# A change to a kernel

A Trainium2 kernel in raw Bass. Each change is traced through the code before it is run; then its result is given, and at the end why.

## The inputs

From the reference program:

~~~python
kernel_name = 'mk_decoder_postln_d2_seqx_r8_9ce74a'
~~~

The reference program's inputs, by name, type and shape:

~~~text
x: float32 [128, 64, 128]
ctx_1024: float32 [128, 64, 128]
itok_SxS2_0_2016: int32 [64, 64]
fside_BxSxS2_0: float32 [128, 64, 64]
mask_BxSxS2_ff0: float32 [128, 64, 64]
L0_attn_Wqkv_w: float32 [384, 128]
L0_attn_Wqkv_b: float32 [384]
L0_attn_conv_w: float32 [128, 128, 3]
L0_attn_conv_b: float32 [128]
L0_attn_out_w: float32 [128, 128]
L0_attn_out_b: float32 [128]
L0_xattn_igate_w: float32 [8, 384]
L0_xattn_igate_b: float32 [8]
L0_xattn_fgate_w: float32 [8, 384]
L0_xattn_fgate_b: float32 [8]
L0_xattn_rpe: float32 [2017, 128]
L0_xattn_ln_w: float32 [128]
L0_xattn_ln_b: float32 [128]
L0_ffn_ln1_g: float32 [128]
L0_ffn_ln1_b: float32 [128]
L0_ffn_Wqkv: float32 [128, 384]
L0_ffn_Wproj: float32 [128, 128]
L0_ffn_ln2_g: float32 [128]
L0_ffn_ln2_b: float32 [128]
L0_ffn_Wgate: float32 [128, 8]
L0_ffn_W1: float32 [8, 128, 512]
L0_ffn_b1: float32 [8, 512]
L0_ffn_W2: float32 [8, 512, 128]
L0_ffn_b2: float32 [8, 128]
L1_attn_wq: float32 [128, 128]
L1_attn_wk: float32 [128, 32]
L1_attn_wv: float32 [128, 32]
L1_attn_wo: float32 [128, 128]
L1_xattn_Wq: float32 [128, 128]
L1_xattn_bq: float32 [128]
L1_xattn_Wk: float32 [128, 128]
L1_xattn_bk: float32 [128]
L1_xattn_Wv: float32 [128, 128]
L1_xattn_bv: float32 [128]
L1_xattn_Wo: float32 [128, 128]
L1_xattn_bo: float32 [128]
L1_ffn_Wr: float32 [128, 16]
L1_ffn_br: float32 [16]
L1_ffn_W1: float32 [16, 128, 128]
L1_ffn_b1: float32 [16, 128]
L1_ffn_g1: float32 [16, 128]
L1_ffn_be1: float32 [16, 128]
L1_ffn_W2: float32 [16, 128, 128]
L1_ffn_b2: float32 [16, 128]
~~~

## The kernel

This version passes the check below. Parts that the changes do not touch are left out, as marked.

~~~python
from contextlib import ExitStack
from typing import NamedTuple
import numpy as np
import concourse.bass as bass
from concourse import mybir
F32 = mybir.dt.float32
BF16 = mybir.dt.bfloat16
I32 = mybir.dt.int32
U32 = mybir.dt.uint32
ACT = mybir.ActivationFunctionType
ALU = mybir.AluOpType
AX = mybir.AxisListType.X
P = 128
S = 64
D = 128
NB = P // S
H = 16
HD = D // H
MH = 8
MD = D // MH
NR = 2
V = 4
U = 2
CREDIT = 2
UN = 4
E0, F0 = 8, 4
E1 = 16
# ... lines 28 to 31 left out
SCALE = HD ** -0.5
# ... lines 33 to 62 left out
    at, out = 0, {}
# ... lines 64 to 67 left out
def build(nc, T, out):
    B = T["x"].shape[0]
    NT = B * S // P
# ... lines 71 to 73 left out
    with ExitStack() as ctx:
# ... lines 75 to 90 left out
        ident, ident16, causal16 = const("ident"), const16("ident16"), const16("causal16")
        scores_ps = ps("scores_ps", [P, U, NR, 512])
        turned_ps = ps("turned_ps", [P, 2, 512])
        heads_ps = ps("heads_ps", [P, 512])
        desk_ps = ps("desk_ps", [P, 512])
# ... lines 96 to 98 left out
        def both(name, n, dt=F32):
# ... lines 100 to 103 left out
        k_raw, q_ring = sb("k_raw", [P, P]), sb("q_ring", [P, U, P])
        x_T, q_T, o_T, ctx_o, y = both("x_T", P), both("q_T", P), both("o_T", P), both("ctx_o", D), both("y", D)
        turned, probs = both("turned", H * S), both("probs", H * S)
        k_bd, v_bd = both("k_bd", H // NR * P), both("v_bd", 8 * NB * 2 * (HD + 1))
        row_max, recip = both("row_max", H), both("recip", H)
# ... lines 109 to 128 left out
        k_ring = k_bd + [shared[:, 1024 * k:1024 * k + 1024] for k in range(2)]
# ... lines 130 to 134 left out
        c_in, c_two, hop_in = both("c_in", D), both("c_two", NB * D), both("hop_in", MH * S)
        c_T = both("c_T", P)
# ... lines 137 to 149 left out
        b_sum, xn, r4 = both("b_sum", D), both("xn", D), both("r4", D)
        h_T = both("h_T", P)
        rope_c, rope_s, rope_k = both("rope_c", 2 * P), both("rope_s", 2 * P), both("rope_k", P)
# ... lines 153 to 181 left out
        l_w = sb("l_w", [P, 6, D])
        c_w = sb("c_w", [P, 4, D])
        c_col, c_row = sb("c_col", [P, 4]), sb("c_row", [P, D])
        rt_w, rt_row = sb("rt_w", [P, E1]), sb("rt_row", [P, E1])
        got, got_at, got_w = both("got", 2 * D), both("got_at", 2, U32), both("got_w", 2)
        fm_in, fm = both("fm_in", 2 * S), both("fm", S)
        x5, x6 = both("x5", D), both("x6", D)
        x4, x5b = ([g_diag[u][:, D * k:D * k + D] for k in range(UN)] for u in range(U))
        x5_T, b_v = h_T, [a[:, 0:8 * NB * 2 * (HD + 1)] for a in decay]
        x6_T, b_q, b_k = ([hop_in[u][:, P * k:P * k + P] for u in range(U)] for k in range(3))
        part_sum, x4_raw, a_sum = h_mid, z, y
# ... lines 193 to 197 left out
        logits1 = sb("logits1", [P, NT, E1])
# ... lines 199 to 204 left out
        zeroed = sem("constants_set")
# ... lines 206 to 213 left out
        q1_copied, k_staged, v_copied = (sem(k) for k in ("q1_copied", "k_staged", "v_copied"))
# ... lines 215 to 225 left out
        c_loaded = [sem(f"c_loaded{u}") for u in range(U)]
# ... lines 227 to 237 left out
        got_loaded, x6_stored = ([sem(f"{k}{u}") for u in range(U)] for k in ("got_loaded", "x6_stored"))
# ... lines 239 to 253 left out
        class Signal(NamedTuple):
# ... lines 255 to 257 left out
            def of(self, n, k=None):
                k = self.per if k is None else k
                if isinstance(n, int) and not 0 <= n < NT:
                    return self.sem, self.start + (0 if n < 0 else self.per * NT)
                return self.sem, self.start + self.per * n + k
# ... lines 263 to 271 left out
        def attention(a, tiles, shift_start, shift_per):
            return Attention(Signal(sc_ready[a], tiles), Signal(sub_ready[a], shift_start, shift_per), Signal(exp_ready[a], 2 * tiles, 2),
                             Signal(tr_ready[a], 2 * tiles, 2), Signal(tr_copied[a], 2 * tiles, 2), Signal(pv_ready[a], tiles),
                             Signal(ctx_ready[a], 2 * tiles, 2), Signal(ct_ready[a], tiles))
        def first(name, per=1):
            return Signal(sem(name), 0, per)
        def again(signal, per=1):
            return Signal(signal.sem, signal.start + signal.per * NT, per)
        xc_turned, xc_copied, xb_added, gates_ready, gated, block_done, soft_done, csum_ready, g_spread, gm_ready = (
            first(k) for k in ("xc_turned", "xc_copied", "xb_added", "gates_ready", "gated", "block_done", "soft_done", "csum_ready",
                               "g_spread", "gm_ready"))
        m_spread, m_scored, m_v_ready, m_turned, m_copied, m_weighed = (
            first(k) for k in ("m_spread", "m_scored", "m_v_ready", "m_turned", "m_copied", "m_weighed"))
        m_shift, decayed, mixed, h_squared, m_rstd = (
            first("m_shift", 5), first("decayed", 2), first("mixed", 19), first("h_squared"), first("m_rstd", 4))
        xn_turned, xn_copied, f_roped, f_rotated, f_added, f_spread, f_values, f_v_copied = (
            first(k, 2 if k == "f_added" else 1) for k in ("xn_turned", "xn_copied", "f_roped", "f_rotated", "f_added", "f_spread",
                                                          "f_values", "f_v_copied"))
        f_o_copied, f_out, f_norm, f_rstd, r4_added, h_turned, h_copied, f_logits, f_logits_copied = (
            first(k, 5 if k == "f_norm" else 1) for k in ("f_o_copied", "f_out", "f_norm", "f_rstd", "r4_added", "h_turned", "h_copied",
                                                         "f_logits", "f_logits_copied"))
        a3 = attention(1, NT, 4 * NT, 4)
        x4_turned, x5_turned, x6_turned, c_turned = again(xc_turned), Signal(conv_ready, NT), again(gates_ready), again(csum_ready)
        x4_copied, x5_copied, x6_copied, c_copied = again(xc_copied), Signal(q2_copied, NT), again(m_v_ready), again(m_copied)
        a_roped, a_values, b_values = again(f_roped), Signal(val_ready, NT), again(f_values)
        a_v_copied, b_v_copied = Signal(v_copied, NT), again(f_v_copied)
        b_keys, b_k_copied, b_query, b_q_copied = again(m_scored), Signal(k_staged, NT), again(m_turned), Signal(q1_copied, NT)
        logits_ready, logits_copied = again(f_logits), again(f_logits_copied)
        out_ready = [again(m_weighed), again(f_out)]
        o_copied = [Signal(pad_copied, NT), Signal(oT_copied, NT)]
        norms = [again(mixed, 7), again(m_shift, 5), again(f_norm, 5)]
# ... lines 303 to 309 stand in the diff
        rows0, rows1 = dram("rows0", [NSLOT0, D]), dram("rows1", [NSLOT1, D])
        moe0, moe1 = dram("moe0", [NSLOT0, D]), dram("moe1", [NSLOT1, D])
        c_flat = T["ctx_1024"].rearrange("b s d -> (b s) d")
        x1 = dram("x1", [B * S, D])
# ... lines 314 to 353 left out
        def tile_rows(a, n):
            return a[bass.ds(n * P, P), :]
        W_READY = 5
        PUT_LOADS = 16 * NT // U // PUT
        X4_LOADS, SIDE_LOADS = RING + PUT_LOADS + 16 * NT, RING + PUT_LOADS + 24 * NT
        def live(n):
            return not isinstance(n, int) or 0 <= n < NT
        def after(eng, *signals):
            counts = [n if isinstance(n, int) else eng.to_reg(n) for _, n in signals]
            for (signal, _), n in zip(signals, counts):
                if not isinstance(n, int) or n > 0:
                    eng.wait_ge(signal, n)
# ... lines 366 to 389 left out
        def _(sp):
# ... lines 391 to 487 left out
            def load_slots(q, u):
                sp.wait_ge(s["e_turned"], q + 1)
                sp.dma_start(e_in[u], in0[bass.ds(q, 1)].rearrange("q p n -> p (q n)")).then_inc(e_in_loaded[u], 16)
            def store_slots(q, u):
                sp.wait_ge(s["e_out_done"], q + 3)
                sp.dma_start(out0[bass.ds(q, 1)].rearrange("q p n -> p (q n)"), e_out[u]).then_inc(e_stored[u], 16)
# ... lines 494 to 504 left out
            for u in range(U):
                sp.sem_inc(x6_stored[u], 16)
            fs_flat = T["fside_BxSxS2_0"].rearrange("b s t -> (b s) t")
            mask_flat = T["mask_BxSxS2_ff0"].rearrange("b s t -> (b s) t")
            def load_x4(n, u):
                after(sp, norms[0].of(n - 2, 2))
                sp.dma_start(x_in[u], tile_rows(r4_dram, n)).then_inc(in_loaded[u], 16)
            def load_side(n, u):
                after(sp, c_turned.of(n - 2), fm_added.of(n - 2))
                sp.dma_start(c_in[u], tile_rows(c_flat, n)).then_inc(c_loaded[u], 16)
                sp.dma_start(fm_in[u][:, 0:S], tile_rows(fs_flat, n)).then_inc(c_loaded[u], 16)
# ... lines 516 to 528 stand in the diff
            for u in range(U):
                sp.sem_inc(o_stored[u], 16)
                sp.sem_inc(z_stored[u], 16)
            load_puts(PAIRS // PUT, x6_dram)
            def load6(q, w):
                sp.wait_ge(s["o_turned"], q + 1)
                sp.dma_start(o_in[w].rearrange("p (i d) -> p i d", i=2),
                             rows1[bass.ds(q * 2 * P, 2 * P), :].rearrange("(i p) d -> p i d", p=P))\
# ... lines 537 to 550 left out
            def load7(t, u):
                sp.wait_ge(s["c1_done"], t + u + 1)
                sp.dma_start(x_in[u], tile_rows(x6_dram, t + u)).then_inc(z_loaded[u], 16)
            def store7(t, u):
                sp.wait_ge(s["ln_done"], LAST_LN + t + u + 3)
                sp.dma_start(tile_rows(out.rearrange("b s d -> (b s) d"), t + u), x_out[u]).then_inc(z_stored[u], 16)
# ... lines 557 to 568 left out
        def _(pe):
# ... lines 570 to 639 left out
            def period(i, j):
# ... lines 641 to 659 left out
                if live(i - 2):
                    pe.wait_ge(oT_copied, i - 1)
                    pe.matmul(heads_of[1][:, 256:384], o_T[1], a_w[:, 6, :], start=True, stop=True,
                              skip_group_check=True).then_inc(s["out_done"], 1)
# ... lines 664 to 683 left out
            with pe.Fori(0, S // U) as r:
                v = U * r
                for u in range(U):
                    pe.wait_ge(hx_loaded[u], 8 * v + 16)
                    pe.wait_ge(desk_empty, HOP_DESK + v + u + 1)
                    pe.transpose(desk_ps[:, 0:B], hx_in[u][0:B], ident[0:B, 0:B]).then_inc(desk_full, 1)
                    keep_busy(SPARE_HOPS)
                for u in range(U):
# ... lines 692 to 697 left out
                    for g in range(NR):
                        last = pe.matmul(scores_ps[0:B, u, g, 0:4 * S], hx_T[u][64 * g:64 * g + 64, 0:B],
                                         hop_bd[u][64 * g:64 * g + 64, :], start=True, stop=True,
                                         skip_group_check=True)
                    last.then_inc(s["hop_done"], 1)
# ... lines 703 to 721 stand in the diff
                after(pe, at.exped.of(n, g + 1))
                for k in range(4):
                    hp = 4 * g + k
                    last = pe.transpose(scores_ps[:, a, g, P * k:P * k + P], probs[a][:, P * hp:P * hp + P], ident)
                last.then_inc(at.turned.sem, 1)
            def weigh5(at, a, v):
                for hp in range(8):
                    for b in range(NB):
                        last = pe.matmul(heads_of[a][S * b:S * b + S, 18 * hp:18 * hp + 18],
                                         turned[a][:, P * hp + S * b:P * hp + S * b + S],
                                         v[:, 36 * hp + 18 * b:36 * hp + 18 * b + 18], start=True, stop=True,
                                         skip_group_check=True)
                last.then_inc(at.weighed.sem, 1)
            def turn_ctx5(at, a, n):
                after(pe, at.ctx.of(n))
                pe.transpose(heads_of[a][:, 384:512], ctx_o[a], ident).then_inc(at.ctx_turned.sem, 1)
            def values5(src_T, w, at):
                wv = w.rearrange("p (g h c) -> p h g c", g=8, h=2)
                for b in range(NB):
                    for par in range(2):
                        last = pe.matmul(desk_ps[S * par:S * par + S, at + S * b:at + S * b + S], src_T[:, S * b:S * b + S],
                                         wv[:, par], start=True, stop=True, skip_group_check=True)
                return last
            mix_ps = heads_of[0]
            def period(i, j):
# ... lines 747 to 764 left out
                if live(i - 1):
                    after(pe, mixed.of(i - 1), f_logits_copied.of(i - 5), f_v_copied.of(i - 2))
                    pe.transpose(desk_ps[:, 0:P], xn[1 - u], ident).then_inc(xn_turned.sem, 1)
                if live(i - 3):
                    turn_ctx5(a3, 1, i - 3)
                if live(i + 7):
# ... lines 771 to 773 left out
                    pe.transpose(mix_ps[:, P:2 * P], c_in[1 - u], ident).then_inc(xc_turned.sem, 1)
# ... lines 775 to 781 left out
                if live(i - 1):
                    after(pe, xn_copied.of(i - 1), m_shift.of(i + 1, 2), f_rotated.of(i - 2))
                    for k in range(4):
                        last = pe.matmul(heads_ps[:, P * k:P * k + P], f_w[:, k, :], h_T[1 - u], start=True, stop=True,
                                         skip_group_check=True)
                    last.then_inc(f_roped.sem, 1)
                    values5(h_T[1 - u], f_w[:, 4, :], 0).then_inc(f_values.sem, 1)
                if live(i + 7):
                    after(pe, xc_copied.of(i + 7))
                    for k, src in enumerate((xT_ring, cT_ring, cT_ring)):
                        last = pe.matmul(mix_ps[:, 0:16], src[(j + 7) % 8], g_w[:, k, :], start=(k == 0), stop=(k == 2),
                                         skip_group_check=True)
                    last.then_inc(gates_ready.sem, 1)
                if live(i - 4):
                    after(pe, f_norm.of(i - 4), f_v_copied.of(i - 1), f_logits_copied.of(i - 5))
                    pe.transpose(desk_ps[:, 0:P], x_out[u], ident).then_inc(h_turned.sem, 1)
# ... lines 798 to 800 left out
                if live(i + 1):
                    after(pe, m_shift.of(i + 1))
                    for k in range(4):
                        last = pe.transpose(scores_ps[:, 0, 0, P * k:P * k + P], probs[0][:, P * k:P * k + P], ident)
                    last.then_inc(m_turned.sem, 1)
                if live(i - 4):
                    after(pe, h_copied.of(i - 4))
# ... lines 808 to 815 stand in the diff
                    for g in range(4):
                        for b in range(NB):
                            at = g * 4 * (MD + 1) + b * 2 * (MD + 1)
                            last = pe.matmul(mix_ps[S * b:S * b + S, 2 * (MD + 1) * g:2 * (MD + 1) * (g + 1)],
                                             turned[0][:, P * g + S * b:P * g + S * b + S],
                                             m_vbd[1 - u][:, at:at + 2 * (MD + 1)], start=True, stop=True,
                                             skip_group_check=True)
# ... lines 823 to 835 left out
            with pe.Fori(0, E0 // 2) as r:
                for i in range(2 * GE):
# ... lines 838 to 850 left out
                    bank = (heads_ps, desk_ps)[u]
                    for f in range(F0):
                        pe.wait_ge(gelu_done, F0 * q + f + 1 + F0)
                        for j in range(J):
                            last = pe.matmul(bank[:, P * j:P * j + P], e_mid[u][:, f, P * j:P * j + P],
                                             e_w2[w][:, f, :], start=(f == 0 and j == 0),
                                             stop=(f == F0 - 1 and j == J - 1), skip_group_check=True)
# ... lines 858 to 861 left out
            def project5(a, n, w):
                after(pe, o_copied[a].of(n))
                pe.matmul(heads_of[a][:, 256:384], o_T[a], w, start=True, stop=True, skip_group_check=True)\
# ... lines 865 to 933 stand in the diff
            def experts_of(q):
                return [pe.value_load(expert_of[0:1, bass.ds(2 * q + i, 1)], min_val=0, max_val=E1 - 1) for i in range(2)]
            def cols(i):
# ... lines 937 to 942 left out
            def layer(q, w, bank, src, weights, biases, waits, done):
# ... lines 944 to 969 left out
        def _(act):
# ... lines 971 to 974 left out
            act.wait_ge(zeroed, U + 1)
# ... lines 976 to 1042 left out
            def exp5(at, a, n, g, scale):
                after(act, at.shift.of(n, at.shift.per // 2 * (g + 1)))
                half = probs[a][:, 512 * g:512 * g + 512]
                act.activation(half, half, ACT.Exp, scale=scale).then_inc(at.exped.sem, 1)
            def copy5(at, a, n, g):
                after(act, at.turned.of(n, g + 1))
                act.activation(turned[a][:, 512 * g:512 * g + 512], scores_ps[:, a, g, :], ACT.Identity)\
                   .then_inc(at.copied.sem, 1)
            def copy_values5(dst, at):
                vv = dst.rearrange("p (g b h c) -> p g b h c", g=8, b=NB, h=2)
                src = desk_ps[:, at:at + P].rearrange("p (b g c) -> p g b c", b=NB, g=8)
                for par in range(2):
                    rows = slice(S * par, S * par + S)
                    last = act.activation(vv[rows, :, :, par, 0:HD], src[rows], ACT.Identity)
                return last
            def period(i, j):
# ... lines 1059 to 1087 left out
                if live(i + 1):
# ... lines 1089 to 1091 left out
                    act.activation(floor[1 - u], cmax[1 - u], ACT.Exp, scale=-1.0).then_inc(decayed.sem, 1)
                if live(i - 1):
                    after(act, f_values.of(i - 1))
                    copy_values5(v_bd[1 - u], 0).then_inc(f_v_copied.sem, 1)
# ... lines 1096 to 1099 left out
                if j4 == 1 and live(i + 3):
# ... lines 1101 to 1103 left out
                    act.activation(soft4[:], exp_abs4[:], ACT.Ln, bias=1.0).then_inc(soft_done.sem, 2)
                if live(i + 1):
                    after(act, m_turned.of(i + 1), m_weighed.of(i))
                    act.activation(turned[0][:, 0:512], scores_ps[:, 0, 0, :], ACT.Identity).then_inc(m_copied.sem, 1)
# ... lines 1108 to 1117 left out
            with act.Fori(0, E0 // 2) as r:
                for i in range(2 * GE):
# ... lines 1120 to 1122 left out
                    for f in range(F0):
                        act.wait_ge(up_done, F0 * q + f + 1)
                        act.activation(e_mid[u][:, f, :], scores_ps[:, f // 2, f % 2, 0:GS], ACT.Gelu,
                                       bias=e_b1[w][:, f:f + 1]).then_inc(gelu_done, 1)
            act.wait_ge(late, 16 * len(late_loads))
            act.wait_ge(w_ready, W_READY + 2)
# ... lines 1129 to 1185 stand in the diff
            def period(i, j, live_pair):
                w = j % 2
                if live_pair(i):
                    experts = [act.value_load(expert_of[0:1, bass.ds(2 * i + k, 1)], min_val=0, max_val=E1 - 1)
                               for k in range(2)]
                    after(act, (s["o_down"], i + 1), (s["o_hturned"], i + 3))
                    for k, e in enumerate(experts):
                        cols = slice(P * k, P * k + P)
                        last = act.activation(o_g_T[w][:, cols], scores_ps[:, w, 1, cols], ACT.Gelu,
                                              scale=o_g[:, bass.ds(e, 1)], bias=o_b[:, bass.ds(e, 1)])
# ... lines 1196 to 1198 left out
        def _(dve):
# ... lines 1200 to 1288 left out
            def stats5(sig, at, k, n, u, src):
                after(dve, sig.of(n, at))
                dve.bn_stats(n_stat[:, k, u, :], src).then_inc(sig.sem, 1)
                after(dve, (w_turned, 1), sig.of(n, at + 1))
                dve.bn_aggr(n_mv[:, k, u, :], n_stat[:, k, u, :]).then_inc(sig.sem, 1)
                after(dve, sig.of(n, at + 2))
                dve.tensor_scalar(n_veps[:, k, u, :], n_mv[:, k, u, 1:2], EPS_LN, None, ALU.add).then_inc(sig.sem, 1)
            def apply5(sig, k, u, dst, src, *waits):
                after(dve, *waits)
                dve.tensor_scalar(dst, src, n_mv[:, k, u, 0:1], n_rstd[:, k, u, :], ALU.subtract, ALU.mult)\
                   .then_inc(sig.sem, 1)
            def divide5(at, a, n):
                after(dve, at.weighed.of(n))
                hv = heads_of[a][:, 0:144].rearrange("p (g c) -> p g c", g=H)
                dve.reciprocal(recip[a], hv[:, :, HD]).then_inc(at.ctx.sem, 1)
                after(dve, at.ctx.of(n, 1))
                dve.tensor_tensor(ctx_o[a].rearrange("p (g c) -> p g c", g=H), hv[:, :, 0:HD],
                                  recip[a].unsqueeze(2).broadcast_to([P, H, HD]), ALU.mult).then_inc(at.ctx.sem, 1)
            def shift5(at, a, n, g):
                sc = scores_ps[:, a, g, :].rearrange("p (h t) -> p h t", t=S)
                best = row_max[a][:, 8 * g:8 * g + 8]
                dve.tensor_reduce(best, sc, AX, ALU.max).then_inc(at.shift.sem, 1)
                after(dve, at.shift.of(n, 2 * g + 1))
                dve.tensor_tensor(probs[a][:, 512 * g:512 * g + 512].rearrange("p (h t) -> p h t", t=S), sc,
                                  best.unsqueeze(2).broadcast_to([P, 8, S]), ALU.subtract).then_inc(at.shift.sem, 1)
            def rope5(sig, u):
                qk = heads_ps[:].rearrange("p (g r n) -> p r g n", g=2, n=P)
                for k, (dst, table) in enumerate(((rope_c, "cos"), (rope_s, "sin"))):
                    last = dve.tensor_tensor(dst[u].rearrange("p (g n) -> p g n", g=2), qk[:, k],
                                             const(table).unsqueeze(1).broadcast_to([P, 2, P]), ALU.mult)
                last.then_inc(sig.sem, 1)
# ... lines 1320 to 1541 left out
            def combine(n, u, rows, count, loads, dst):
                dve.wait_ge(count, loads)
                dve.wait_ge(s["weights_got"], n + 2)
                dve.scalar_tensor_tensor(y[u], rows[:, 0:D], got_w[u][:, 0:1], x_in[u], ALU.mult, ALU.add)\
                   .then_inc(s["c1_done"], 1)
                dve.wait_ge(s["c1_done"], n + 2)
                dve.scalar_tensor_tensor(dst[u], rows[:, D:2 * D], got_w[u][:, 1:2], y[u], ALU.mult, ALU.add)\
                   .then_inc(s["c2_done"], 1)
# ... lines 1550 to 1565 stand in the diff
                dve.scalar_tensor_tensor(part_sum[u], got[u][:, 0:D], got_w[u][:, 0:1], x_in[u], ALU.mult, ALU.add)\
                   .then_inc(norms[0].sem, 1)
                after(dve, norms[0].of(n, 2))
                dve.scalar_tensor_tensor(x4_raw[u], got[u][:, D:2 * D], got_w[u][:, 1:2], part_sum[u], ALU.mult, ALU.add)\
# ... lines 1570 to 1608 stand in the diff
            route(2, E1, logits1, False)
            dve.sem_inc(routed, 1)
            def cols(i):
                return slice(P * i, P * i + P)
            def period(i, j, live_pair):
# ... lines 1614 to 1617 left out
                if live_pair(i - 2):
                    after(dve, (s["o_down"], i + 1), (o_stored[w], 8 * (i - 2 - w) + 16))
                    dve.tensor_copy(o_out[w], (heads_ps, desk_ps)[w][:, 0:2 * P]).then_inc(s["o_out_done"], 1)
# ... lines 1621 to 1656 left out
        def _(pool):
# ... lines 1658 to 1698 left out
            def rstd5(sig, k, u):
                pool.tensor_tensor(n_rstd[:, k, u, :], n_veps[:, k, u, :], minus_half[:, 0:1], ALU.pow).then_inc(sig.sem, 1)
            def spread5(dst, src, table):
                heads = dst.shape[1] // P
                return pool.tensor_tensor(dst.rearrange("p (h t) -> p h t", t=P), src.unsqueeze(1).broadcast_to([P, heads, P]),
                                          const(table).unsqueeze(2).broadcast_to([P, heads, P]), ALU.mult)
# ... lines 1705 to 1723 left out
                    spread5(k_ring[2 + 1 - u], rope_k[1 - u], "head16").then_inc(f_spread.sem, 1)
# ... lines 1725 to 1777 left out
            last.then_inc(zeroed, 1)
            pool.wait_ge(zeroed, U + 2)
            for u in range(U):
                pool.wait_ge(e_stored[u], 16 * GE * E0 // 2 + 16)
            def get5(n, u):
                after(pool, norms[0].of(n - 2, 3))
                pool.tensor_copy(got_at[u], slot_get[:, :, bass.ds(n, 1)].rearrange("p k t -> p (k t)"))\
                    .then_inc(s["got_ready"], 1)
                after(pool, (routed, 1), (s["got_ready"], CREDIT + n + 1))
                for k in range(2):
                    pool.indirect_dma_start(out=got[u][:, D * k:D * k + D], out_offset=None, in_=moe0,
                                            in_offset=bass.IndirectOffsetOnAxis(ap=got_at[u][:, k:k + 1], axis=0))\
# ... lines 1790 to 1821 stand in the diff
            def period(i, j, live_pair):
                w = j % 2
                if live_pair(i + 1):
# ... lines 1825 to 1865 left out
~~~

## The check

Each version is built for the chip and then run in the instruction-level simulator with its race detector on. The run must end, and the outputs must be finite and agree with the reference within bounds. A version can fail by a data race, a semaphore race, a deadlock, NaN or inf, wrong values, a read of memory that it has not written, or a refusal by the build. The simulator fills memory that was never written with NaN and refuses most reads of bytes that still belong to an earlier tile. The race detector takes semaphore waits and drains, with what follows from them, as order. Queue order serves between TensorE's matmuls and transposes, except in the row-tile case below; on another engine it does not order a compute instruction's write after an earlier compute instruction's read, whatever the distance. It also counts as data races, when nothing orders them, two engines on one PSUM bank and 32-partition quadrant, reads included; two matmuls from different row tiles of one tiling mode into one bank and quadrant; and two Pool instructions in which different Q7 cores both read or both write the same 16 partitions, the cores being counted from each operand's start partition. A wait on an engine's compute instruction covers its earlier compute instructions. Most reads of SBUF or PSUM bytes last written under another tensor's name are refused, padding included.

## Change 1, to the kernel above

~~~diff
--- before.py
+++ after.py
@@ -303,7 +303,7 @@
         norm_rstd = [again(m_rstd), again(f_rstd), again(r4_added)]
         rotated, rope_added, a_spread, b_spread = again(f_rotated), again(f_added, 2), again(m_spread), again(f_spread)
         fm_added, x5b_added = again(g_spread), again(xb_added)
-        a5 = [attention(0, NT, 4 * NT, 4), attention(1, 2 * NT, 8 * NT, 6)]
+        a5 = [attention(0, NT, 4 * NT, 4), attention(1, 2 * NT, 8 * NT, 4)]
         hop_dram = dram("hop_dram", [B * S, MH * S])
         xn_dram, r4_dram = dram("xn_dram", [B * S, D]), dram("r4_dram", [B * S, D])
         x6_dram = dram("x6_dram", [B * S, D])
@@ -516,13 +516,13 @@
                 sp.dma_start(fm_in[u][:, S:2 * S], tile_rows(mask_flat, n)).then_inc(c_loaded[u], 16)
             def period(i, j):
                 u = j % U
-                if live(i - 4):
-                    after(sp, norms[2].of(i - 4))
-                    sp.dma_start(tile_rows(x6_dram, i - 4), x6[u]).then_inc(x6_stored[u], 16)
                 if live(i + 4):
                     load_x4(i + 4, u)
-                if live(i):
-                    load_side(i, u)
+                if live(i + 2):
+                    load_side(i + 2, u)
+                if live(i - 2):
+                    after(sp, norms[2].of(i - 2))
+                    sp.dma_start(tile_rows(x6_dram, i - 2), x6[u]).then_inc(x6_stored[u], 16)
             periods(sp, period, -4)
             for u in range(U):
                 sp.wait_ge(x6_stored[u], 16 * (NT // U) + 16)
@@ -703,19 +703,21 @@
             pe.wait_ge(desk_empty, HOP_DESK + S + 1)
             pe.wait_ge(s["hop_out0"], S + CREDIT)
             pe.wait_ge(s["hop_out1"], S + CREDIT)
-            def masks(a, bank):
-                pe.matmul(bank, ident16, causal16.unsqueeze(1).broadcast_to([P, 8, S]), start=True, stop=False,
-                          skip_group_check=True)
-            def scores5(at, a, q, keys, causal):
-                if causal:
-                    for g in range(NR):
-                        masks(a, scores_ps[:, a, g, :])
+            def causal5(a):
+                for g in range(NR):
+                    pe.matmul(scores_ps[:, a, g, :], ident16, causal16.unsqueeze(1).broadcast_to([P, 8, S]),
+                              start=True, stop=False, skip_group_check=True)
+            def bias5(a, bias):
+                for g in range(NR):
+                    pe.matmul(scores_ps[:, a, g, :], ident, bias.unsqueeze(1).broadcast_to([P, 8, S]),
+                              start=True, stop=False, skip_group_check=True)
+            def scores5(at, a, q, keys):
                 by_pair = keys.rearrange("p (h t) -> p h t", t=P)
                 for g in range(NR):
                     rows = slice(64 * g, 64 * g + 64)
                     for b in range(NB):
                         last = pe.matmul(scores_ps[S * b:S * b + S, a, g, :], q[rows, S * b:S * b + S],
-                                         by_pair[rows, :, S * b:S * b + S], start=not causal, stop=True,
+                                         by_pair[rows, :, S * b:S * b + S], start=False, stop=True,
                                          skip_group_check=True)
                 last.then_inc(at.score.sem, 1)
             def turn5(at, a, n, g):
@@ -808,8 +810,10 @@
                     pe.matmul(desk_ps[:, 0:8], x_T[u], f_gate[:], start=True, stop=True, skip_group_check=True)\
                       .then_inc(f_logits.sem, 1)
                 if live(i - 1):
-                    after(pe, f_spread.of(i - 1), a3.copied.of(i - 2))
-                    scores5(a3, 1, q_ring[:, 1 - u, :], k_ring[2 + 1 - u], True)
+                    after(pe, a3.copied.of(i - 2))
+                    causal5(1)
+                    after(pe, (zeroed, U + 1), f_spread.of(i - 1))
+                    scores5(a3, 1, q_ring[:, 1 - u, :], k_ring[2 + 1 - u])
                 if live(i + 1):
                     after(pe, m_copied.of(i + 1), m_v_ready.of(i + 1), gated.of(i + 7), block_done.of(i + 5) if j4 == 2 else gated.of(i + 7),
                           mixed.of(i, 5))
@@ -865,69 +869,75 @@
                   .then_inc(out_ready[a].sem, 1)
             def period(i, j):
                 u = j % U
-                if live(i - 3):
-                    after(pe, a5[1].copied.of(i - 3), norms[2].of(i - 4, 1), b_v_copied.of(i - 3))
+                if live(i):
+                    after(pe, norms[1].of(i), a_v_copied.of(i + 2), b_v_copied.of(i))
+                    pe.transpose(desk_ps[:, 0:P], x5[u], ident).then_inc(x5_turned.sem, 1)
+                if live(i - 1):
+                    after(pe, a5[1].copied.of(i - 1), norms[2].of(i - 2, 1), b_v_copied.of(i - 1))
                     weigh5(a5[1], 1, b_v[1 - u])
-                if live(i - 1):
-                    project5(0, i - 1, l_w[:, 5, :])
+                if live(i):
+                    after(pe, x5_copied.of(i))
+                    pe.matmul(desk_ps[:, 0:P], c_w[:, 0, :], x5_T[u], start=True, stop=True, skip_group_check=True)\
+                      .then_inc(b_query.sem, 1)
+                    after(pe, fm_added.of(i), a5[1].copied.of(i - 1))
+                    bias5(1, fm[u])
+                if live(i + 1):
+                    turn5(a5[0], 0, i + 1, 0)
+                if live(i):
+                    after(pe, (zeroed, U + 1), b_q_copied.of(i), b_spread.of(i))
+                    scores5(a5[1], 1, b_q[u], k_ring[2 + u])
+                if live(i - 1):
+                    turn_ctx5(a5[1], 1, i - 1)
+                if live(i + 1):
+                    turn5(a5[0], 0, i + 1, 1)
+                if live(i - 2):
+                    after(pe, norms[2].of(i - 2), b_q_copied.of(i), logits_copied.of(i - 3))
+                    pe.transpose(desk_ps[:, 0:P], x6[u], ident).then_inc(x6_turned.sem, 1)
+                if live(i + 1):
+                    after(pe, (c_loaded[1 - u], SIDE_LOADS + 24 * (i + 1 - (1 - u)) + 48), b_q_copied.of(i), a_v_copied.of(i + 2), b_v_copied.of(i))
+                    pe.transpose(desk_ps[:, P:2 * P], c_in[1 - u], ident).then_inc(c_turned.sem, 1)
+                if live(i - 1):
+                    project5(1, i - 1, c_w[:, 3, :])
+                if live(i + 1):
+                    after(pe, a5[0].copied.of(i + 1), norms[1].of(i, 1), a_v_copied.of(i + 1))
+                    weigh5(a5[0], 0, v_bd[1 - u])
+                if live(i + 3):
+                    after(pe, norms[0].of(i + 3), rotated.of(i + 2))
+                    pe.transpose(heads_ps[:, 0:P], x4[(j + 3) % UN], ident).then_inc(x4_turned.sem, 1)
+                if live(i - 2):
+                    after(pe, x6_copied.of(i - 2), c_copied.of(i + 1))
+                    pe.matmul(desk_ps[:, 0:E1], x6_T[u], rt_w[:], start=True, stop=True, skip_group_check=True)\
+                      .then_inc(logits_ready.sem, 1)
+                if live(i + 1):
+                    after(pe, c_copied.of(i + 1), x6_copied.of(i - 2))
+                    pe.matmul(desk_ps[:, P:2 * P], c_w[:, 1, :], c_T[1 - u], start=True, stop=True, skip_group_check=True)\
+                      .then_inc(b_keys.sem, 1)
+                if live(i):
+                    turn5(a5[1], 1, i, 0)
                 if live(i + 2):
-                    after(pe, norms[0].of(i + 2), rotated.of(i + 1))
-                    pe.transpose(heads_ps[:, 0:P], x4[(j + 2) % UN], ident).then_inc(x4_turned.sem, 1)
-                if live(i - 2):
-                    after(pe, (zeroed, U + 1), b_q_copied.of(i - 2), b_spread.of(i - 2), a5[1].copied.of(i - 3))
-                    scores5(a5[1], 1, b_q[u], k_ring[2 + u], False)
-                if live(i - 4):
-                    after(pe, norms[2].of(i - 4), a_v_copied.of(i + 1), b_q_copied.of(i - 2), logits_copied.of(i - 5))
-                    pe.transpose(desk_ps[:, 0:P], x6[u], ident).then_inc(x6_turned.sem, 1)
-                if live(i - 1):
-                    after(pe, (c_loaded[1 - u], SIDE_LOADS + 24 * (i - 1 - (1 - u)) + 48), a_v_copied.of(i + 1), b_q_copied.of(i - 2))
-                    pe.transpose(desk_ps[:, P:2 * P], c_in[1 - u], ident).then_inc(c_turned.sem, 1)
-                if live(i):
-                    turn5(a5[0], 0, i, 0)
-                    turn5(a5[0], 0, i, 1)
-                if live(i - 3):
-                    turn_ctx5(a5[1], 1, i - 3)
+                    after(pe, a5[0].copied.of(i + 1))
+                    causal5(0)
+                if live(i + 1):
+                    turn_ctx5(a5[0], 0, i + 1)
                 if live(i + 2):
-                    after(pe, x4_copied.of(i + 2))
+                    after(pe, (zeroed, U + 1), a_spread.of(i + 2))
+                    scores5(a5[0], 0, q_ring[:, u, :], k_ring[u])
+                if live(i + 3):
+                    after(pe, x4_copied.of(i + 3))
                     for k in range(4):
-                        last = pe.matmul(heads_ps[:, P * k:P * k + P], l_w[:, k, :], x_T[u], start=True, stop=True,
+                        last = pe.matmul(heads_ps[:, P * k:P * k + P], l_w[:, k, :], x_T[1 - u], start=True, stop=True,
                                          skip_group_check=True)
                     last.then_inc(a_roped.sem, 1)
-                if live(i - 4):
-                    after(pe, x6_copied.of(i - 4), c_copied.of(i - 1))
-                    pe.matmul(desk_ps[:, 0:E1], x6_T[u], rt_w[:], start=True, stop=True, skip_group_check=True)\
-                      .then_inc(logits_ready.sem, 1)
-                if live(i - 1):
-                    after(pe, c_copied.of(i - 1), x6_copied.of(i - 4))
-                    pe.matmul(desk_ps[:, P:2 * P], c_w[:, 1, :], c_T[1 - u], start=True, stop=True, skip_group_check=True)\
-                      .then_inc(b_keys.sem, 1)
-                if live(i):
-                    after(pe, a5[0].copied.of(i), norms[1].of(i - 1, 1), a_v_copied.of(i))
-                    weigh5(a5[0], 0, v_bd[u])
-                if live(i - 3):
-                    project5(1, i - 3, c_w[:, 3, :])
-                if live(i + 2):
-                    after(pe, logits_copied.of(i - 4), b_k_copied.of(i - 1), a_v_copied.of(i + 1))
-                    values5(x_T[u], l_w[:, 4, :], 0).then_inc(a_values.sem, 1)
-                if live(i - 1):
-                    after(pe, logits_copied.of(i - 4), b_k_copied.of(i - 1))
+                if live(i + 1):
+                    project5(0, i + 1, l_w[:, 5, :])
+                if live(i):
+                    turn5(a5[1], 1, i, 1)
+                if live(i + 3):
+                    after(pe, logits_copied.of(i - 2), b_k_copied.of(i + 1))
+                    values5(x_T[1 - u], l_w[:, 4, :], 0).then_inc(a_values.sem, 1)
+                if live(i + 1):
+                    after(pe, logits_copied.of(i - 2), b_k_copied.of(i + 1))
                     values5(c_T[1 - u], c_w[:, 2, :], P).then_inc(b_values.sem, 1)
-                if live(i - 2):
-                    turn5(a5[1], 1, i - 2, 0)
-                if live(i + 1):
-                    after(pe, a_spread.of(i + 1), a5[0].copied.of(i))
-                    scores5(a5[0], 0, q_ring[:, 1 - u, :], k_ring[1 - u], True)
-                if live(i - 2):
-                    turn5(a5[1], 1, i - 2, 1)
-                if live(i - 1):
-                    after(pe, norms[1].of(i - 1), a_v_copied.of(i + 2), b_v_copied.of(i - 1))
-                    pe.transpose(desk_ps[:, 0:P], x5[1 - u], ident).then_inc(x5_turned.sem, 1)
-                if live(i):
-                    turn_ctx5(a5[0], 0, i)
-                if live(i - 1):
-                    after(pe, x5_copied.of(i - 1))
-                    pe.matmul(desk_ps[:, 0:P], c_w[:, 0, :], x5_T[1 - u], start=True, stop=True, skip_group_check=True)\
-                      .then_inc(b_query.sem, 1)
             periods(pe, period, -4)
             count(2, E1)
             pe.wait_ge(counts_read, 2)
@@ -1129,57 +1139,57 @@
             act.wait_ge(zeroed, U + 2)
             def period(i, j):
                 u = j % U
-                if live(i + 2):
-                    after(act, x4_turned.of(i + 2))
-                    act.activation(x_T[u], heads_ps[:, 0:P], ACT.Identity).then_inc(x4_copied.sem, 1)
-                if live(i - 4):
-                    after(act, x6_turned.of(i - 4), c_turned.of(i - 1))
-                    act.activation(x6_T[u], desk_ps[:, 0:P], ACT.Identity).then_inc(x6_copied.sem, 1)
-                if live(i - 1):
-                    after(act, c_turned.of(i - 1))
-                    act.activation(c_T[1 - u], desk_ps[:, P:2 * P], ACT.Identity).then_inc(c_copied.sem, 1)
-                if live(i):
-                    copy5(a5[0], 0, i, 0)
-                    copy5(a5[0], 0, i, 1)
-                if live(i - 3):
-                    after(act, a5[1].ctx_turned.of(i - 3))
+                if live(i):
+                    after(act, x5_turned.of(i))
+                    act.activation(x5_T[u], desk_ps[:, 0:P], ACT.Identity).then_inc(x5_copied.sem, 1)
+                if live(i + 1):
+                    exp5(a5[0], 0, i + 1, 0, SCALE)
+                if live(i):
+                    after(act, b_query.of(i))
+                    act.activation(b_q[u], desk_ps[:, 0:P], ACT.Identity, bias=c_col[:, 2:3], scale=SCALE)\
+                       .then_inc(b_q_copied.sem, 1)
+                if live(i + 1):
+                    exp5(a5[0], 0, i + 1, 1, SCALE)
+                    copy5(a5[0], 0, i + 1, 0)
+                if live(i - 1):
+                    after(act, a5[1].ctx_turned.of(i - 1))
                     act.activation(o_T[1], heads_of[1][:, 384:512], ACT.Identity, bias=c_col[:, 3:4])\
                        .then_inc(o_copied[1].sem, 1)
-                if live(i - 4):
-                    after(act, logits_ready.of(i - 4), b_keys.of(i - 1))
-                    act.activation(logits1[:, bass.ds(i - 4, 1), :].rearrange("p t e -> p (t e)"), desk_ps[:, 0:E1], ACT.Identity)\
+                if live(i + 1):
+                    copy5(a5[0], 0, i + 1, 1)
+                if live(i - 2):
+                    after(act, x6_turned.of(i - 2), c_turned.of(i + 1))
+                    act.activation(x6_T[u], desk_ps[:, 0:P], ACT.Identity).then_inc(x6_copied.sem, 1)
+                if live(i + 1):
+                    after(act, c_turned.of(i + 1))
+                    act.activation(c_T[1 - u], desk_ps[:, P:2 * P], ACT.Identity).then_inc(c_copied.sem, 1)
+                if live(i):
+                    exp5(a5[1], 1, i, 0, 1.0)
+                if live(i + 3):
+                    after(act, x4_turned.of(i + 3))
+                    act.activation(x_T[1 - u], heads_ps[:, 0:P], ACT.Identity).then_inc(x4_copied.sem, 1)
+                if live(i - 2):
+                    after(act, logits_ready.of(i - 2), b_keys.of(i + 1))
+                    act.activation(logits1[:, bass.ds(i - 2, 1), :].rearrange("p t e -> p (t e)"), desk_ps[:, 0:E1], ACT.Identity)\
                        .then_inc(logits_copied.sem, 1)
-                if live(i - 1):
-                    after(act, b_keys.of(i - 1), b_spread.of(i - 3))
+                if live(i + 1):
+                    after(act, b_keys.of(i + 1), b_spread.of(i - 1))
                     act.activation(b_k[1 - u], desk_ps[:, P:2 * P], ACT.Identity, bias=c_col[:, 1:2])\
                        .then_inc(b_k_copied.sem, 1)
-                if live(i - 2):
-                    exp5(a5[1], 1, i - 2, 0, 1.0)
-                if live(i + 2):
-                    after(act, a_values.of(i + 2), b_values.of(i - 1))
-                    copy_values5(v_bd[u], 0).then_inc(a_v_copied.sem, 1)
-                if live(i - 2):
-                    exp5(a5[1], 1, i - 2, 1, 1.0)
-                if live(i - 1):
-                    after(act, b_values.of(i - 1))
+                if live(i):
+                    copy5(a5[1], 1, i, 0)
+                if live(i + 1):
+                    after(act, a5[0].ctx_turned.of(i + 1))
+                    act.activation(o_T[0], heads_of[0][:, 384:512], ACT.Identity).then_inc(o_copied[0].sem, 1)
+                if live(i):
+                    exp5(a5[1], 1, i, 1, 1.0)
+                    copy5(a5[1], 1, i, 1)
+                if live(i + 3):
+                    after(act, a_values.of(i + 3), b_values.of(i + 1))
+                    copy_values5(v_bd[1 - u], 0).then_inc(a_v_copied.sem, 1)
+                if live(i + 1):
+                    after(act, b_values.of(i + 1))
                     copy_values5(b_v[1 - u], P).then_inc(b_v_copied.sem, 1)
-                if live(i - 2):
-                    copy5(a5[1], 1, i - 2, 0)
-                    copy5(a5[1], 1, i - 2, 1)
-                if live(i - 1):
-                    after(act, x5_turned.of(i - 1))
-                    act.activation(x5_T[1 - u], desk_ps[:, 0:P], ACT.Identity).then_inc(x5_copied.sem, 1)
-                if live(i):
-                    after(act, a5[0].ctx_turned.of(i))
-                    act.activation(o_T[0], heads_of[0][:, 384:512], ACT.Identity).then_inc(o_copied[0].sem, 1)
-                if live(i + 1):
-                    exp5(a5[0], 0, i + 1, 0, SCALE)
-                if live(i - 1):
-                    after(act, b_query.of(i - 1))
-                    act.activation(b_q[1 - u], desk_ps[:, 0:P], ACT.Identity, bias=c_col[:, 2:3], scale=SCALE)\
-                       .then_inc(b_q_copied.sem, 1)
-                if live(i + 1):
-                    exp5(a5[0], 0, i + 1, 1, SCALE)
             periods(act, period, -4)
             route_exponentials(2, E1)
             act.wait_ge(routed, 2)
@@ -1550,16 +1560,6 @@
             def get_weights(n, tile, u):
                 dve.tensor_copy(got_w[u], weight[:, :, bass.ds(tile, 1)].rearrange("p k t -> p (k t)"))\
                    .then_inc(s["weights_got"], 1)
-            def bias_and_shift5(n, u, g):
-                biased = probs[1][:, 512 * g:512 * g + 512].rearrange("p (h t) -> p h t", t=S)
-                best = row_max[1][:, 8 * g:8 * g + 8]
-                dve.tensor_tensor(biased, scores_ps[:, 1, g, :].rearrange("p (h t) -> p h t", t=S),
-                                  fm[u].unsqueeze(1).broadcast_to([P, 8, S]), ALU.add).then_inc(a5[1].shift.sem, 1)
-                after(dve, a5[1].shift.of(n, 3 * g + 1))
-                dve.tensor_reduce(best, biased, AX, ALU.max).then_inc(a5[1].shift.sem, 1)
-                after(dve, a5[1].shift.of(n, 3 * g + 2))
-                dve.tensor_tensor(biased, biased, best.unsqueeze(2).broadcast_to([P, 8, S]), ALU.subtract)\
-                   .then_inc(a5[1].shift.sem, 1)
             def combine5(n, u):
                 dve.tensor_copy(got_w[u], weight[:, :, bass.ds(n, 1)].rearrange("p k t -> p (k t)")).then_inc(norms[0].sem, 1)
                 after(dve, norms[0].of(n, 1), (in_loaded[u], X4_LOADS + 8 * (n - u) + 16), (got_loaded[u], 16 * (n - u) + 32))
@@ -1570,39 +1570,41 @@
                    .then_inc(norms[0].sem, 1)
             def period(i, j):
                 u = j % U
-                if live(i + 2):
-                    apply5(norms[0], 0, u, x4[(j + 2) % UN], x4_raw[u], norm_rstd[0].of(i + 2), x4_turned.of(i - 2))
-                if live(i - 4):
-                    apply5(norms[2], 2, u, x6[u], b_sum[u], norm_rstd[2].of(i - 4), (x6_stored[u], 8 * (i - 4 - u) + 16), x6_turned.of(i - 6))
-                if live(i - 3):
-                    divide5(a5[1], 1, i - 3)
-                if live(i - 1):
-                    after(dve, out_ready[0].of(i - 1))
-                    dve.tensor_tensor(a_sum[1 - u], heads_of[0][:, 256:384], x4[(j - 1) % UN], ALU.add).then_inc(norms[1].sem, 1)
-                    stats5(norms[1], 1, 1, i - 1, 1 - u, a_sum[1 - u])
-                if live(i - 2):
-                    after(dve, a5[1].score.of(i - 2), fm_added.of(i - 2))
-                    bias_and_shift5(i - 2, u, 0)
-                if live(i - 1):
-                    apply5(norms[1], 1, 1 - u, x5[1 - u], a_sum[1 - u], norm_rstd[1].of(i - 1), x5_turned.of(i - 3), x5b_added.of(i - 3))
-                if live(i - 2):
-                    bias_and_shift5(i - 2, u, 1)
-                if live(i):
-                    divide5(a5[0], 0, i)
-                if live(i + 2):
-                    after(dve, a_roped.of(i + 2), rope_added.of(i))
-                    rope5(rotated, u)
-                if live(i - 3):
-                    after(dve, out_ready[1].of(i - 3), x5b_added.of(i - 3))
-                    dve.tensor_tensor(b_sum[1 - u], heads_of[1][:, 256:384], x5b[(j - 3) % UN], ALU.add).then_inc(norms[2].sem, 1)
-                    stats5(norms[2], 1, 2, i - 3, 1 - u, b_sum[1 - u])
+                if live(i + 1):
+                    after(dve, a5[0].score.of(i + 1))
+                    shift5(a5[0], 0, i + 1, 0)
+                if live(i - 1):
+                    divide5(a5[1], 1, i - 1)
+                if live(i + 1):
+                    shift5(a5[0], 0, i + 1, 1)
                 if live(i + 3):
                     combine5(i + 3, 1 - u)
                     stats5(norms[0], 3, 0, i + 3, 1 - u, x4_raw[1 - u])
-                if live(i + 1):
-                    after(dve, a5[0].score.of(i + 1))
-                    shift5(a5[0], 0, i + 1, 0)
-                    shift5(a5[0], 0, i + 1, 1)
+                if live(i):
+                    after(dve, a5[1].score.of(i))
+                    shift5(a5[1], 1, i, 0)
+                if live(i - 1):
+                    after(dve, out_ready[1].of(i - 1), x5b_added.of(i - 1))
+                    dve.tensor_tensor(b_sum[1 - u], heads_of[1][:, 256:384], x5b[(j - 1) % UN], ALU.add).then_inc(norms[2].sem, 1)
+                    stats5(norms[2], 1, 2, i - 1, 1 - u, b_sum[1 - u])
+                if live(i + 3):
+                    apply5(norms[0], 0, 1 - u, x4[(j + 3) % UN], x4_raw[1 - u], norm_rstd[0].of(i + 3), x4_turned.of(i - 1))
+                if live(i + 1):
+                    divide5(a5[0], 0, i + 1)
+                if live(i):
+                    shift5(a5[1], 1, i, 1)
+                if live(i - 1):
+                    apply5(norms[2], 2, 1 - u, x6[1 - u], b_sum[1 - u], norm_rstd[2].of(i - 1),
+                           (x6_stored[1 - u], 8 * (i - 1 - (1 - u)) + 16), x6_turned.of(i - 3))
+                if live(i + 1):
+                    after(dve, out_ready[0].of(i + 1))
+                    dve.tensor_tensor(a_sum[1 - u], heads_of[0][:, 256:384], x4[(j + 1) % UN], ALU.add).then_inc(norms[1].sem, 1)
+                    stats5(norms[1], 1, 1, i + 1, 1 - u, a_sum[1 - u])
+                if live(i + 3):
+                    after(dve, a_roped.of(i + 3), rope_added.of(i + 1))
+                    rope5(rotated, 1 - u)
+                if live(i + 1):
+                    apply5(norms[1], 1, 1 - u, x5[1 - u], a_sum[1 - u], norm_rstd[1].of(i + 1), x5_turned.of(i - 1), x5b_added.of(i - 1))
             periods(dve, period, -4)
             dve.wait_ge(*logits_copied.of(NT - 1))
             link(dve.tensor_tensor(logits1[:], logits1[:], rt_row[:].unsqueeze(1).broadcast_to([P, NT, E1]), ALU.add))
@@ -1790,32 +1792,33 @@
                         .then_inc(got_loaded[u], 16)
             def period(i, j):
                 u = j % U
-                if live(i - 1):
-                    after(pool, (c_loaded[1 - u], SIDE_LOADS + 24 * (i - 1 - (1 - u)) + 48), a5[1].shift.of(i - 3))
+                if live(i + 1):
+                    after(pool, (c_loaded[1 - u], SIDE_LOADS + 24 * (i + 1 - (1 - u)) + 48), a5[1].score.of(i - 1))
                     pool.tensor_tensor(fm[1 - u], fm_in[1 - u][:, 0:S], fm_in[1 - u][:, S:2 * S], ALU.add)\
                         .then_inc(fm_added.sem, 1)
-                    after(pool, norms[1].of(i - 1, norms[1].per - 1))
-                    rstd5(norm_rstd[1], 1, 1 - u)
-                if live(i + 4):
-                    get5(i + 4, u)
-                if live(i - 1):
-                    after(pool, norms[1].of(i - 1), norms[2].of(i - 5, 1))
-                    pool.tensor_tensor(x5b[(j - 1) % UN], x5[1 - u], c_row[:], ALU.add).then_inc(x5b_added.sem, 1)
-                    after(pool, b_k_copied.of(i - 1), a5[1].score.of(i - 3))
-                    spread5(k_ring[2 + 1 - u], b_k[1 - u], "head16").then_inc(b_spread.sem, 1)
-                if live(i + 2):
-                    after(pool, rotated.of(i + 2), a5[0].score.of(i))
-                    pool.tensor_tensor(q_ring[:, u, :], rope_c[u][:, 0:P], rope_s[u][:, 0:P], ALU.add).then_inc(rope_added.sem, 1)
-                    pool.tensor_tensor(rope_k[u], rope_c[u][:, P:2 * P], rope_s[u][:, P:2 * P], ALU.add).then_inc(rope_added.sem, 1)
-                if live(i - 3):
-                    after(pool, norms[2].of(i - 3, norms[2].per - 1))
-                    rstd5(norm_rstd[2], 2, 1 - u)
-                if live(i + 2):
-                    after(pool, rope_added.of(i + 2))
-                    spread5(k_ring[u], rope_k[u], "head16").then_inc(a_spread.sem, 1)
                 if live(i + 3):
                     after(pool, norms[0].of(i + 3, norms[0].per - 1))
                     rstd5(norm_rstd[0], 0, 1 - u)
+                if live(i + 4):
+                    get5(i + 4, u)
+                if live(i - 1):
+                    after(pool, norms[2].of(i - 1, norms[2].per - 1))
+                    rstd5(norm_rstd[2], 2, 1 - u)
+                if live(i + 1):
+                    after(pool, b_k_copied.of(i + 1), a5[1].score.of(i - 1))
+                    spread5(k_ring[2 + 1 - u], b_k[1 - u], "head16").then_inc(b_spread.sem, 1)
+                    after(pool, norms[1].of(i + 1, norms[1].per - 1))
+                    rstd5(norm_rstd[1], 1, 1 - u)
+                if live(i + 3):
+                    after(pool, rotated.of(i + 3), a5[0].score.of(i + 1))
+                    pool.tensor_tensor(q_ring[:, 1 - u, :], rope_c[1 - u][:, 0:P], rope_s[1 - u][:, 0:P], ALU.add).then_inc(rope_added.sem, 1)
+                    pool.tensor_tensor(rope_k[1 - u], rope_c[1 - u][:, P:2 * P], rope_s[1 - u][:, P:2 * P], ALU.add).then_inc(rope_added.sem, 1)
+                if live(i + 1):
+                    after(pool, norms[1].of(i + 1), norms[2].of(i - 3, 1))
+                    pool.tensor_tensor(x5b[(j + 1) % UN], x5[1 - u], c_row[:], ALU.add).then_inc(x5b_added.sem, 1)
+                if live(i + 3):
+                    after(pool, rope_added.of(i + 3))
+                    spread5(k_ring[1 - u], rope_k[1 - u], "head16").then_inc(a_spread.sem, 1)
             periods(pool, period, -4)
             pool.wait_ge(routed, 2)
             put([RING + PUT_LOADS + 24 * NT] * 2 + [RING + PUT_LOADS + 48 * NT] * 2, rows1, NSLOT1)
~~~

### Trace

1. Hunks.
 - `a5[1]` shift signal goes from 6 to 4 per tile (`sub_ready[1]`, start 8*NT).
 - SP: side loads move from tile i to i+2, the x6 store from i-4 to i-2.
 - PE helpers: `causal5` is split from `scores5` and `bias5` is new; every `scores5` matmul now has `start=False`.
 - a3: the mask is issued ahead of the `f_spread` wait.
 - PE, ACT, DVE and Pool of the last attention phase: new order and offsets. `bias_and_shift5` is gone; `bias5(1, fm[u])` plus `shift5` replace it. Banks: `scores_ps` (four), `heads_of[0/1]`, `heads_ps`, `desk_ps`.

2. Shift signal. `shift5` increments twice per g, so four per tile. `exp5` waits `per // 2 * (g + 1)` = 2, 4, and `shift5` waits `2 * g + 1` = 1, 3. a3 occupies 4NT..8NT of that semaphore, so a start of 8NT is consistent. The counts agree.

3. Does the bias through PSUM equal the old sum? `ident` and `fm` are F32; out is [P, 8, S], 512 columns, one bank. `start=True` covers 128 partitions, so all bits of the bank are set, and the score matmuls on rows 64g with `start=False` add. The skill's PSUM page states that add rule. Between `bias5(1)` and `scores5(a5[1])` PE writes only `scores_ps[:, 0, 0]`; between `causal5(0)` and its scores only `turn_ctx5` into `heads_of[0]`. No other `start=True` hits those banks. The exponent scale is 1.0 and b_q carries SCALE, as before. A mask of -inf would make 0 times inf a NaN in the identity product; the inputs are left out, so that stays a small risk.

4. Races on `fm`. PE reads fm[u] after `fm_added.of(i)`. Pool rewrites fm[1-u] for tile i+1 after `a5[1].score.of(i - 1)`; score(i-1) follows bias(i-1) on PE. `fm_in` reloads after `fm_added.of(n - 2)`. Closed.

5. The a3 mask runs early. Could bank `scores_ps[:, 1]` still be read? `a3.copied.of(i - 2)` covers tile i-2's transposes, and for the first tile PE has already passed `hop_out0` and `hop_out1`. `zeroed` at U+1 is already waited by ACT at its start, so the wait cannot block for phase 5's increment.

6. `desk_ps`, period i.
 - x5 transpose(i) waits `a_v_copied.of(i + 2)` and `b_v_copied.of(i)`, the two copies from period i-1.
 - b_query waits x5_copied; x6 and c transposes wait `b_q_copied.of(i)`.
 - ACT's x6 copy waits both x6_turned and c_turned, so PE is not writing then. logits and b_keys each wait x6_copied(i-2) and c_copied(i+1).
 - ACT's logits copy waits both results; values5 waits logits_copied(i-2) and b_k_copied(i+1); ACT's v copy waits a_values and b_values.

7. Prologue suspicion: at i=-2, `values5` for tile 1 waits only clamped counts, while ACT may be copying tile 0's values out of desk. PE has, however, waited `x4_copied.of(1)` in that period before the rope matmuls, and that ACT instruction stands behind the period -3 copy in ACT's order. A wait on an engine's compute instruction covers its earlier compute instructions, so it is ordered. At i=-1 the c transpose waits a_v_copied(1). At i=NT the x6 transpose waits b_q_copied clamped to NT and logits_copied(NT-3).

8. Other banks.
 - `scores_ps[0]`: causal0(i+2) waits `a5[0].copied.of(i + 1)`; turn g waits exp g, which follows shift g. At i=-2, earlier Gelu reads are covered by PE's `gelu_done` waits.
 - `scores_ps[1]`: bias(i) waits copied(i-1).
 - `heads_of[1]`: weigh waits norms[2].of(i-2, 1), then divide, transpose, copy, project, add, each waiting on the last. `heads_of[0]` likewise, with norms[1].of(i, 1).
 - `heads_ps`: x4 transpose waits rotated(i+2).

9. SBUF slots.
 - x4[(j+3)%4] for tile i+3 replaces tile i-1. PE's read: x4_turned(i-1). DVE's own read in `a_sum` at period i-2: `stats5` waits `norms[1].of(i-1, 1)`, so it is ordered by a wait.
 - x5b slot (i+1)%4: Pool waits norms[2].of(i-3, 1), the reader of tile i-3.
 - x6[1-u], tile i-1: for n=3, 8*(3-1)+16=32, which is the initial 16 plus tile 1's store. Correct.
 - a_sum(i+1) overwrites what apply(i-1) read: out_ready(i+1) follows weigh0, which waits norms[1].of(i, 1), after that apply.
 - rope_k: Pool's write for i+3 follows a5[0].score.of(i+1), which needed a_spread(i+1).
 - v_bd[1-u] and b_v[1-u]: a_values(i+3) and b_values(i+1) stand after both weigh5 calls on PE. row_max, probs: a score wait reaches back past the previous exp and transposes. k_ring, q_ring: score waits two tiles back.
 - c_in: parity u holds tile i+2; reload waits c_turned(i). `SIDE_LOADS + 24*(n-parity)+48` for n=0 is 48, three loads; it matches.

10. Signal order per tile. norms[0]: combine 1-3, stats 4-6, apply 7, all for i+3 in one period in that order. norms[1] for i+1 and norms[2] for i-1 do 1-5 in order. No interleaving between tiles on one semaphore.

11. Deadlock, period i. Could PE's early waits loop?
 - DVE shift0 g0 needs score0(i+1) from period i-1; ACT exp, PE turn g0, copy follow.
 - scores1(i) needs b_q (ACT third) and b_spread(i) from Pool period i-1; shift1 g0 follows.
 - turn_ctx1(i-1) needs divide1, DVE's second; its copy and project1 precede b_sum on DVE.
 - x4 transpose needs apply0(i+3), needing Pool rstd0 after combine, placed before it; b_sum, ahead of apply0 on DVE, needs project1, ahead of the x4 transpose on PE.
 - divide0 needs weigh0, before the x4 transpose. ACT's o_T[0] copy follows copy1 g0, which needs turn1 g0 from exp1 g0: all earlier. turn1 g1 needs exp1 g1, after o_T[0], which needs turn_ctx0, earlier on PE.
 - a_sum needs project0; rope needs a_roped; apply1 needs rstd1, which Pool reaches after b_spread(i+1) (b_k_copied, earlier on ACT). Pool's rstd2 needs b_sum only.
 - SP's three waits all lie in period i-1 or earlier.
 No edge returns, and clamped counts serve both ends. `periods` is left out; lookahead stays at 4 and the deepest lag shrinks.

12. Forecast: no fault is found. The riskiest new access is PE reading `fm[u]` and accumulating scores onto it in `scores_ps[:, 1]`; `after(pe, fm_added.of(i), a5[1].copied.of(i - 1))` closes it. The remaining doubt lies with mask values and left-out lines. A pass is expected.

Verdict before the run: it passes the check (chance of passing: 84 in 100).

### Result

The version passed the check. It also gave the right result on a Trainium2 chip.

## Why change 1 passed

A near version failed with a data race:

~~~text
PsumBankConflict: PSUM bank conflict (core 0): PE WRITE(desk_ps) and the earlier Activation READ(desk_ps) both use PSUM bank 7, partitions 0-31, and nothing orders them: the earlier instruction is Activation instruction #3807 and engine PE is only synchronized with Activation instructions through #3806.
Prior Instruction I-11546 : ACT Activation wait:S[m_scored]>=128 out=[dt.float32@logits1_set+992:[[1024, 128], [1, 16]]] in=[dt.float32@desk_ps_set:[[512, 128], [1, 16]], 0, 1, 0] func=ActivationFunctionType.Identity  update:S[f_logits_copied]++1
[cut]
~~~

From that version to this one:

~~~diff
--- before.py
+++ after.py
@@ -813,5 +813,5 @@
                     after(pe, a3.copied.of(i - 2))
                     causal5(1)
-                    after(pe, f_spread.of(i - 1))
+                    after(pe, (zeroed, U + 1), f_spread.of(i - 1))
                     scores5(a3, 1, q_ring[:, 1 - u, :], k_ring[2 + 1 - u])
                 if live(i + 1):
@@ -892,5 +892,5 @@
                     turn5(a5[0], 0, i + 1, 1)
                 if live(i - 2):
-                    after(pe, norms[2].of(i - 2), b_q_copied.of(i))
+                    after(pe, norms[2].of(i - 2), b_q_copied.of(i), logits_copied.of(i - 3))
                     pe.transpose(desk_ps[:, 0:P], x6[u], ident).then_inc(x6_turned.sem, 1)
                 if live(i + 1):
@@ -921,5 +921,5 @@
                     turn_ctx5(a5[0], 0, i + 1)
                 if live(i + 2):
-                    after(pe, a_spread.of(i + 2))
+                    after(pe, (zeroed, U + 1), a_spread.of(i + 2))
                     scores5(a5[0], 0, q_ring[:, u, :], k_ring[u])
                 if live(i + 3):
~~~

`desk_ps[:, 0:P]` is most exposed in the drain. In period i, PE turns x6 of tile i-2 into columns that ACT's logits copy of tile i-3 reads in period i-1; from period NT on, that copy is their last ACT reader.

Mid-run, `b_q_copied.of(i)` covers that read: ACT's b_q copy of period i stands behind it, and a wait on an engine's compute instruction covers its earlier compute instructions.

After the last tile that count clamps. The message fixes NT: `b_keys` starts at NT, so a clamped wait of 128 means NT=64; offset 992 = 62*16 is tile 62's row of `logits1`. ACT copies it in period 64, after its x6 copy. In period 65 PE turns x6 of tile 63. `b_q_copied.of(65)` still means tile 63, period 63. The newest ACT point PE has waited for is the x6 copy of tile 62, just ahead of the logits copy, which fits "through #3806" against #3807. PE therefore writes the bank that ACT may be reading.

`logits_copied.of(i - 3)` in the x6 transpose's wait is tile 62's copy there, so the order is explicit. The rule is the check's, and the skill's PSUM page calls such an overlap a hardware error. The message as printed names the PE write only by tensor and bank, but the code leaves only the x6 transpose of tile 63: PE's next write of `desk_ps`, the logits matmul, waits `x6_copied.of(63)`, which ACT makes after the logits copy of tile 62. The other two differing lines wait for `zeroed` at U + 1, a count that ACT itself waits for at its start, so they cannot order this late read. The near version on a chip: not run.

The trace in hindsight. The forecast was right. Steps 6 and 7 bear on it most: they order the writes of `desk_ps` behind ACT's reads in the periods that they trace. 

Step 7 tested the drain only at "i=NT", where `logits_copied(NT-3)` is redundant: `weigh5` of that period already waits `a5[1].copied.of(i - 1)`, and ACT makes that copy after the logits copy. Period NT+1, where `logits_copied(NT-2)` alone orders the pair, was not run, and step 6's list of waits omits it.

Step 12 called the `fm` accumulation riskiest; the near version broke on the bank instead. The pass settles the mask doubt of step 3 for these inputs. Steps 5 and 11 rested in part on left-out lines.

To carry over. When a software pipeline's offsets move, run every shared PSUM bank through the drain periods past NT: a wait whose tile index clamps stops covering the other engine's later reads, so each such read that no other wait covers needs a wait of its own.
